# A change to a kernel

A Trainium2 kernel in Tile. Each change is traced through the code before it is run; then its result is given, and at the end why.

## The inputs

The reference program's inputs, by name, type and shape:

~~~text
x: float32 [8, 256, 512]
ctx_2048: float32 [8, 256, 512]
mask_1x1xSxS2_fc1: float32 [1, 1, 256, 256]
mask_Bx1xSxS2_ff1: float32 [8, 1, 256, 256]
L0_xattn_w_q: float32 [512, 512]
L0_xattn_w_k: float32 [512, 512]
L0_xattn_w_v: float32 [512, 512]
L0_xattn_w_o: float32 [512, 512]
L0_xattn_alpha: float32 []
L1_xattn_Wqkv0: float32 [3072, 256]
L1_xattn_Wqkv1: float32 [3072, 256]
L1_xattn_Winj0: float32 [3072, 256]
L1_xattn_Winj1: float32 [3072, 256]
L1_xattn_Wo: float32 [256, 1024]
L1_xattn_bo: float32 [256]
L1_xattn_r_w_bias: float32 [16, 64]
L2_xattn_ln1_s: float32 [512]
L2_xattn_ln1_b: float32 [512]
L2_xattn_w_qkv: float32 [512, 1536]
L2_xattn_b_qkv: float32 [1536]
L2_xattn_w_ao: float32 [512, 512]
L2_xattn_b_ao: float32 [512]
L2_xattn_ln2_s: float32 [512]
L2_xattn_ln2_b: float32 [512]
L2_xattn_w_q: float32 [512, 512]
L2_xattn_b_q: float32 [512]
L2_xattn_w_kv: float32 [512, 1024]
L2_xattn_b_kv: float32 [1024]
L2_xattn_w_co: float32 [512, 512]
L2_xattn_b_co: float32 [512]
L2_xattn_ln3_s: float32 [512]
L2_xattn_ln3_b: float32 [512]
L2_xattn_w1: float32 [512, 2048]
L2_xattn_b1: float32 [2048]
L2_xattn_w2: float32 [2048, 512]
L2_xattn_b2: float32 [512]
L3_xattn_ln1_w: float32 [512]
L3_xattn_ln1_b: float32 [512]
L3_xattn_ln2_w: float32 [512]
L3_xattn_ln2_b: float32 [512]
L3_xattn_maa_x: float32 [512]
L3_xattn_maa_w1: float32 [512, 160]
L3_xattn_maa_w2: float32 [5, 32, 512]
L3_xattn_maa_stack: float32 [1, 5, 512]
L3_xattn_time_decay: float32 [512]
L3_xattn_td_w1: float32 [512, 64]
L3_xattn_td_w2: float32 [64, 512]
L3_xattn_u: float32 [32, 16, 1]
L3_xattn_Wr: float32 [512, 512]
L3_xattn_Wk: float32 [512, 512]
L3_xattn_Wv: float32 [512, 512]
L3_xattn_Wg: float32 [512, 512]
L3_xattn_Wo: float32 [512, 512]
L3_xattn_gn_w: float32 [512]
L3_xattn_gn_b: float32 [512]
L3_xattn_ffn_maa_k: float32 [512]
L3_xattn_ffn_maa_r: float32 [512]
L3_xattn_Wfk: float32 [512, 512]
L3_xattn_Wfr: float32 [512, 512]
L3_xattn_Wfv: float32 [512, 512]
~~~

## The kernel

This version passes the check below. Parts that the changes do not touch are left out, as marked.

~~~python
import math
from contextlib import ExitStack
from itertools import chain
import numpy as _np
import concourse.bass as bass
import concourse.tile as tile
from concourse import mybir
from concourse._compat import with_exitstack
from concourse.masks import make_identity
F32 = mybir.dt.float32
F32R = mybir.dt.float32r
AF = mybir.ActivationFunctionType
# ... lines 13 to 16 left out
P = 128
SH = 256
H = 512
class K:
# ... lines 21 to 24 left out
    def hi(self, eng, dst, src):
        nc = self.nc
        if eng == "a":
            nc.scalar.copy(dst, src)
        elif eng == "v":
            nc.vector.tensor_copy(dst, src)
        else:
            nc.gpsimd.tensor_scalar(dst, src, 1.0, 1.0, ALU.mult, ALU.mult)
    def lo(self, eng, dst, src, hi):
        nc = self.nc
        e = nc.vector if eng == "v" else nc.gpsimd
        e.tensor_tensor(dst, src, hi.bitcast(F32), ALU.subtract)
    def split(self, hi, lo, src, e1="a", e2="v"):
        self.hi(e1, hi, src)
        self.lo(e2, lo, src, hi)
# ... lines 40 to 45 left out
def layer0(k, B, ident, xn, xT, cT, wq, wk, wv, woT, alpha, zout):
    tc, nc = k.tc, k.nc
    scale = 1.0 / math.sqrt(H)
    with ExitStack() as ctx:
        wp = ctx.enter_context(tc.tile_pool(name="l0w", bufs=1, reuse_waits="tile"))
# ... lines 51 to 55 left out
        with tc.tile_pool(name="l0s", bufs=2, reuse_waits="tile") as sp:
            for (a, b, dh, dl) in ((wk, wq, MTh, MTl), (wv, woT, WVh, WVl)):
                hl = []
                for nm, src in (("a", a), ("b", b)):
                    f = sp.tile([P, 4, H], F32, tag="wf", name="wf")
                    nc.sync.dma_start(f, src.rearrange("(c p) h -> p c h", p=P))
                    h_ = sp.tile([P, 4, H], F32R, tag="wh" + nm, name="wh")
                    l_ = sp.tile([P, 4, H], F32R, tag="wl" + nm, name="wl")
# ... lines 64 to 71 left out
        ip = ctx.enter_context(tc.tile_pool(name="l0i", bufs=2, reuse_waits="tile"))
        sp = ctx.enter_context(tc.tile_pool(name="l0t", bufs=2, reuse_waits="tile"))
        s2 = ctx.enter_context(tc.tile_pool(name="l0sm", bufs=3, reuse_waits="tile"))
        pp = ctx.enter_context(tc.tile_pool(name="l0p", bufs=2, space=PSUM, reuse_waits="tile"))
        for bp in range(B // 2):
            b0 = 2 * bp
            xc = {}
            for nm, src in (("c", cT), ("x", xT)):
# ... lines 80 to 82 left out
                h_ = ip.tile([P, 4, 2, SH], F32R, tag=nm + "h", name="inh")
                l_ = ip.tile([P, 4, 2, SH], F32R, tag=nm + "l", name="inl")
# ... lines 85 to 94 left out
            for bb in range(2):
                b = b0 + bb
                uh = sp.tile([P, 2, H], F32R, name="uh"); ul = sp.tile([P, 2, H], F32R, name="ul")
                for st in range(2):
                    ps = gp.tile([P, H], F32, tag="g", name="g")
                    sl = slice(st * P, st * P + P)
                    k.mm3(ps, [(ch[:, c, bb, sl], cl[:, c, bb, sl], WVh[:, c], WVl[:, c]) for c in range(4)])
                    k.split(uh[:, st], ul[:, st], ps)
                S = pp.tile([P, 2, SH], F32, tag="S", name="S")
                for it in range(2):
                    sl = slice(it * P, it * P + P)
# ... lines 106 to 108 left out
                nb = s2.tile([P, 2], F32, name="nb")
                nc.vector.tensor_scalar(nb, mx, -scale, None, ALU.mult)
                sm = s2.tile([P, 2], F32, name="sm")
# ... lines 112 to 118 left out
                T = pp.tile([P, 2, SH], F32, tag="T", name="T")
# ... lines 120 to 124 left out
                xr = s2.tile([P, 2, H], F32, name="xr")
                nc.sync.dma_start(xr, xn[b].rearrange("(t p) h -> p t h", p=P))
                z = s2.tile([P, 2, H], F32, name="z")
                for it in range(2):
                    ps = gp.tile([P, H], F32, tag="g", name="g")
                    sl = slice(it * P, it * P + P)
# ... lines 131 to 133 left out
def layer1(k, B, ident, z, u, w, woT, bo, rwb, zout):
    tc, nc = k.tc, k.nc
    NP = 8
    NU = (B // 2) * NP
    ET = mybir.EngineType
    with ExitStack() as ctx:
        E = ctx.enter_context
# ... lines 141 to 146 left out
        with tc.tile_pool(name="l1zz", bufs=1, reuse_waits="tile") as zzp:
            zz = zzp.tile([64, 512], F32, name="zz")
            nc.vector.memset(zz, 0.0)
            for i in range(2):
                for bb in range(2):
                    for h in range(2):
                        r = 64 + 2 * bb + h
                        nc.scalar.copy(X2s[i][64:128, bb, h], zz)
                        nc.vector.tensor_scalar(K2s[i][64:128, bb, h], ident[64:128, r:r + 1].broadcast_to((64, 512)), -1.0, None, ALU.mult)
        xp = pool(name="l1x", bufs=2)
# ... lines 157 to 160 left out
        bot = op.tile([P, 2], F32, name="bot", bufs=1); nc.sync.dma_start(bot, bo)
# ... lines 162 to 166 left out
        sm = pool(name="l1s", bufs=2)
# ... lines 168 to 172 left out
        U, A, posts = {}, {}, []
# ... lines 174 to 178 left out
        def acts(bp, q):
            d = A[bp]
            f, c = d["f", q], q % 2
            h_ = zp.tile([P, 2, 512], F32R, tag=f"{q}h", name="zh")
            l_ = zp.tile([P, 2, 512], F32R, tag=f"{q}l", name="zl")
            k.split(h_, l_, f, "a", "v" if q % 2 or bp == 0 else "p")
            d[q] = h_, l_
            if q == 0:
                d["acc"] = ap_.tile([P, 2, 2, 512], F32, tag="acc", name="acc")
            if q < 2:
                nc.scalar.activation(d["acc"][:, c], f, AF.Identity, bias=bot[:, c:c + 1])
# ... lines 190 to 192 left out
        def weights(un, t, eng="pp"):
# ... lines 194 to 196 left out
            for i in range(2):
                k.split(wh[:, i], wl[:, i], wf[:, i], *eng)
            U[un]["w", t] = wh, wl
        def gemm(un, t, i, part):
# ... lines 201 to 214 left out
            if i == 0:
                if t == 0:
                    d["X1"], d["X2"] = xp.tile([P, 2, 2, 512], F32R, tag="X1", name="X1"), X2s[un % 2]
                elif t == 1:
                    d["K1"], d["K2"] = xp.tile([P, 2, 2, 512], F32R, tag="K1", name="K1"), K2s[un % 2]
                else:
                    d["VT"] = vp.tile([P, 2, 512], F32, tag="VT", name="VT", bufs=1)
            bias = lambda h: rb[h * 64:h * 64 + 64, un % NP:un % NP + 1]
            def act():
                if t == 2:
                    nc.scalar.copy(d["VT"][:, :, hs], ps)
                for h in range(2 if t < 2 else 0):
                    src = ps[h * 64:h * 64 + 64]
                    if t == 0:
                        nc.scalar.activation(d["X1"][0:64, :, h, hs], src, AF.Identity, bias=bias(h))
                    else:
                        nc.scalar.copy(d["K1"][0:64, :, h, hs], src)
            def rest():
                for h in range(2):
                    src = ps[h * 64:h * 64 + 64]
                    if t == 0:
                        nc.vector.scalar_tensor_tensor(d["X1"][64:128, :, h, hs], src, bias(h), d["X1"][0:64, :, h, hs].bitcast(F32), ALU.add, ALU.subtract)
                    else:
                        nc.vector.tensor_tensor(d["K2"][0:64, :, h, hs], src, d["K1"][0:64, :, h, hs].bitcast(F32), ALU.subtract)
                if i == 1:
                    a_, b_ = (d["X2"][0:64], d["X1"][0:64]) if t == 0 else (d["K1"][64:128], d["K1"][0:64])
                    for bb in range(2):
                        k.hi("p", a_[:, bb], b_[:, bb].bitcast(F32))
            posts.append((act, rest if t < 2 else None))
        def turn_v(un, bb):
# ... lines 245 to 248 left out
            v = d["V", bb] = vp.tile([P, 4, P], F32, tag="V", name="V")
            posts.append((lambda: nc.scalar.copy(v, ps), None))
        def row_max(un, m):
            d = U[un]
            bb, h, it = m // 2 % 2, m % 2, m // 4
            if m == 0:
                d["mc"] = sm.tile([P, 4, 4], F32, name="mc")
            ps = p_s.tile([P, 512], F32, tag="s", name="s")
            nc.tensor.matmul(ps, d["X1"][:, bb, h, it * P:it * P + P], d["K1"][:, bb, h], start=True, stop=True)
            nc.vector.tensor_reduce(d["mc"][:, it, 2 * bb + h:2 * bb + h + 1], ps, AX.X, ALU.max)
        def max_rows(un):
            d = U[un]
            pm = p_s.tile([4, 512], F32, tag="s", name="pm")
            for it in range(4):
                nc.tensor.transpose(pm[:, it * P:it * P + P], d["mc"][:, it], ident)
            for bb in range(2):
                for h in range(2):
                    nc.scalar.copy(d["X2"][64:68, bb, h], pm)
        def probs(un, s):
# ... lines 268 to 271 left out
                d["P", s // 2] = ppl.tile([P, 2, 512], F32, tag="P", name="Pt")
# ... lines 273 to 275 left out
            ins = nc.scalar.activation(d["P", s // 2][:, h], ps, AF.Exp, scale=0.125)
            if un == NU - 1 and s >= 12:
                k.mark["a" if s < 15 else "a2"] = getattr(ins, "ins", ins)
        def pv(un, g):
            d = U[un]
            bb, j = divmod(g, 4)
            if j == 0:
                d["pav"] = p_a.tile([P, 512], F32, tag="av", name="pav")
            pav, Pt = d["pav"], d["P", g]
            for h in range(2):
                nc.tensor.matmul(pav[h * 64:h * 64 + 64], d["V", bb][:, j, h * 64:h * 64 + 64], Pt[:, h], start=(j == 0), stop=(j == 3))
            if j == 1:
                d["Q", bb] = ppl.tile([P, 2, 512], F32, tag="Q", name="Q", bufs=2)
                ins = nc.vector.tensor_tensor(d["Q", bb], d["P", g - 1], Pt, ALU.add)
                if un == NU - 1 and bb == 1:
                    k.mark["v"] = getattr(ins, "ins", ins)
            elif j > 1:
                nc.vector.tensor_tensor(d["Q", bb], d["Q", bb], Pt, ALU.add)
            if j == 3:
                av = d["av", bb] = ap_.tile([P, 512], F32, tag="av", name="av", bufs=3)
                posts.append((lambda: nc.scalar.copy(av, pav), None))
# ... lines 297 to 299 left out
        def wo_split(un):
            wo = U[un]["wo"] = [op.tile([P, SH], F32R, tag=n, name=n) for n in ("woh", "wol")]
            k.split(*wo, U[un]["wof"], "p", "p")
        def sums(un):
# ... lines 304 to 307 left out
            def spread():
                ss = ap_.tile([P, 512], F32, tag="av", name="ss", bufs=3)
                nc.scalar.copy(ss, ps)
# ... lines 311 to 313 left out
                rr = sm.tile([P, 16], F32, tag="rr", name="rr")
                nc.sync.dma_start(rr, d1.rearrange("r (q c) -> (r q) c", c=16))
                d["rr"] = rr
            posts.append((spread, None))
        def sums2(un):
            d = U[un]
            r2 = sm.tile([P, 16], F32, tag="r2", name="r2")
# ... lines 321 to 327 left out
        def sums_now(un, bb):
# ... lines 329 to 333 left out
            r = sm.tile([P, 8], F32, tag="r2", name="r2")
            nc.vector.reciprocal(r, ps)
            D = ppl.tile([P, 2, 512], F32, tag="P", name="D")
            for h in range(2):
                for it in range(4):
                    nc.vector.tensor_scalar(D[:, h, it * P:it * P + P], ident, r[:, 4 * h + it:4 * h + it + 1], None, ALU.mult)
# ... lines 340 to 346 left out
        def heads(un, bb, eng="ap"):
            d = U[un]
            an = d["av", bb]
            nc.vector.tensor_tensor(an, an, d["r", bb], ALU.mult)
            d["a", bb] = [ap_.tile([P, 512], F32R, tag=n, name=n, bufs=1) for n in ("ah", "al")]
            k.split(*d["a", bb], an, *eng)
        def outproj(un, bb, ot):
# ... lines 354 to 358 left out
            posts.append((lambda: nc.vector.tensor_tensor(acc[:, ot, bb], acc[:, ot, bb], po, ALU.add), None))
        def centre(bp, bb):
# ... lines 361 to 366 left out
            def post():
                for ot in range(2):
                    x = acc[:, ot, bb]
                    ins = nc.vector.tensor_tensor(x, x, ps, ALU.subtract)
# ... lines 371 to 373 left out
            posts.append((None, post))
        def variance(bp, bb):
# ... lines 376 to 380 left out
            if bb == 0:
                d["va"] = sm.tile([P, 8], F32, tag="va", name="va", bufs=1)
            posts.append((None, lambda: nc.vector.tensor_copy(d["va"][:, 4 * bb:4 * bb + 4], ps)))
        def deviation(bp):
            va = A[bp]["va"]
            nc.scalar.activation(va, va, AF.Sqrt, bias=k.eps)
            nc.vector.reciprocal(va, va)
        def spread_dev(bp, bb):
            d = A[bp]
            D = d["D", bb] = ppl.tile([P, 2, 4, P], F32, tag="P", name="D")[:, 0]
            for it in range(4):
                nc.vector.tensor_scalar(D[:, it], ident, d["va"][:, 4 * bb + it:4 * bb + it + 1], None, ALU.mult)
        def normed(bp, bb):
# ... lines 394 to 396 left out
            def post():
                for ot in range(2):
                    x = d["acc"][:, ot, bb]
                    nc.vector.tensor_tensor(x, x, ps.rearrange("p q c -> p (q c)"), ALU.mult)
                nc.sync.dma_start(zout[2 * bp + bb].rearrange("(t p) l -> p t l", p=P), d["acc"][:, :, bb])
            posts.append((None, post))
# ... lines 403 to 416 left out
        for un in range(-1, NU + 1):
# ... lines 418 to 421 left out
            for s in range(16):
                todo, posts = posts, []
                for f, _ in todo:
                    if f:
                        f()
                if s < 7:
                    for _, f in todo:
                        if f:
                            f()
                if prv and s == 0:
                    pv(un - 1, 7)
                    posts.pop()[0]()
# ... lines 434 to 452 left out
                if cur and s >= 2 and s % 2 == 0:
                    pv(un, s // 2 - 1)
                if s >= 7:
                    for _, f in todo:
                        if f:
                            f()
                if prv and not end:
                    if s == 1:
                        sums(un - 1)
# ... lines 462 to 528 left out
def ln_rows(k, pool, dst, src, n):
    nc = k.nc
    mv = pool.tile([P, n, 2], F32, tag="mv", name="mv")
    for i in range(n):
        st = pool.tile([P, 6], F32, tag="st", name="st")
        nc.vector.bn_stats(st, src[i])
        nc.vector.bn_aggr(mv[:, i], st)
    sd = pool.tile([P, n], F32, tag="sd", name="sd")
    nc.scalar.activation(sd, mv[:, :, 1], AF.Sqrt, bias=k.eps)
    rd = pool.tile([P, n], F32, tag="rd", name="rd")
    nc.vector.reciprocal(rd, sd)
    for i in range(n):
        nc.vector.tensor_scalar(dst[i], src[i], mv[:, i, 0:1], rd[:, i:i + 1], ALU.subtract, ALU.mult)
def attention(k, B, ident, xin, xout, wq, wk, wv, wo, bq, bk, bv, bo, lns, lnb, mask, kvT):
    tc, nc = k.tc, k.nc
    HD = 32
    scale = 1.0 / math.sqrt(HD)
    self_kv = kvT is None
    NB = B // 2
    with ExitStack() as ctx:
        E = ctx.enter_context
        sp = E(tc.tile_pool(name="atp", bufs=4, reuse_waits="tile"))
        ip = E(tc.tile_pool(name="ati", bufs=1, reuse_waits="tile"))
        sm = E(tc.tile_pool(name="atm", bufs=4, reuse_waits="tile"))
        cp = E(tc.tile_pool(name="atc", bufs=1, reuse_waits="tile"))
        hl = E(tc.tile_pool(name="ath", bufs=1, reuse_waits="tile"))
        cp2 = E(tc.tile_pool(name="atd", bufs=1, reuse_waits="tile"))
        qp = E(tc.tile_pool(name="atq", bufs=2, reuse_waits="tile"))
        xp = E(tc.tile_pool(name="atx", bufs=2, reuse_waits="tile"))
        pg = E(tc.tile_pool(name="atg", bufs=2, space=PSUM, reuse_waits="tile"))
        p_s = E(tc.tile_pool(name="ats", bufs=2, space=PSUM, reuse_waits="tile"))
        p_a = E(tc.tile_pool(name="ata", bufs=1, space=PSUM, reuse_waits="tile"))
        S, masks = {}, {}
        def load_in(bp):
            d = S[bp] = {}
# ... lines 564 to 579 stand in the diff
            nc.sync.dma_start(t, a.broadcast_to((P, H)))
            return t
        def col(nm, a):
            t = cp2.tile([P, 4], F32, name=nm)
            nc.sync.dma_start(t, a)
            return t
        s_, b_ = row("lns", lns), row("lnb", lnb)
        def pre(eng, ins):
            if eng in k.mark:
                tc.add_manual_dep(k.mark[eng], getattr(ins, "ins", ins).name, mybir.DependencyInfo(mybir.DependencyClass.NoSync, mybir.DependencyReason.DATA))
        def weight(name, src):
            h_, l_ = [(cp2 if name == "wv" else cp).tile([P, 4, H], F32R, name=name + e) for e in "hl"]
            s3 = src.rearrange("(c p) n -> p c n", p=P)
            for c0 in (0, 2):
                f = sp.tile([P, 2, H], F32, tag="T", name="wst")
                nc.sync.dma_start(f, s3[:, c0:c0 + 2])
                for c in (c0, c0 + 1):
                    ins = nc.scalar.copy(h_[:, c], f[:, c - c0])
                    if name != "wv":
                        pre("a", ins)
                    k.lo("v" if name == "wv" else "p", l_[:, c], f[:, c - c0], h_[:, c])
            return h_, l_
        W = {}
        def stats(bp, tks):
            d = S[bp]
            if "mv" not in d:
                d["mv"] = sm.tile([P, 4, 2], F32, tag="mv", name="mv", bufs=2)
            for tk in tks:
                st = sm.tile([P, 6], F32, tag="st", name="st")
                for ins in (nc.vector.bn_stats(st, d["xi"][:, tk]), nc.vector.bn_aggr(d["mv"][:, tk], st)):
                    if bp == 0:
                        pre("v", ins)
            if 3 in tks:
                d["sd"] = sm.tile([P, 4], F32, tag="sd", name="sd", bufs=2)
                ins = nc.scalar.activation(d["sd"], d["mv"][:, :, 1], AF.Sqrt, bias=k.eps)
                if bp == 0:
                    pre("a2", ins)
        def norm(bp, tks):
            d = S[bp]
            if 0 in tks:
                d["rd"] = sm.tile([P, 4], F32, tag="rd", name="rd", bufs=2)
                nc.vector.reciprocal(d["rd"], d["sd"])
            rd = d["rd"]
            for tk in tks:
                x = d["xi"][:, tk]
                ins = nc.vector.tensor_scalar(x, x, d["mv"][:, tk, 0:1], rd[:, tk:tk + 1], ALU.subtract, ALU.mult)
                if bp == 0:
                    pre("v2", ins)
                nc.gpsimd.tensor_tensor(x, x, s_, ALU.mult)
                nc.gpsimd.tensor_tensor(x, x, b_, ALU.add)
        def turn(bp, tk):
            d = S[bp]
            if tk == 0:
                d["x"] = [hl.tile([P, 4, 512], F32R, tag=n, name=n) for n in ("xh", "xl")]
                if self_kv:
                    d["kv"] = d["x"]
            ps = pg.tile([P, 4, P], F32, tag="g", name="g")
            for c in range(4):
# ... lines 638 to 651 stand in the diff
            os_ = slice(t * P, t * P + P)
            ps = pg.tile([P, 2, SH], F32, tag="g", name="g")
            k.mm3(ps, [(W[nm][0][:, c, os_], W[nm][1][:, c, os_], xh[:, c], xl[:, c]) for c in range(4)])
            T = d[nm, t] = qp.tile([96, 2, 4, SH], F32R, tag=nm, name=nm)
            bias = q_ if nm == "q" else k_
            r0 = 64 if nm == "q" else 32
            def act():
                for h in range(4):
                    hs = slice(32 * h, 32 * h + 32)
                    nc.scalar.activation(T[0:32, :, h], ps[hs], AF.Identity, bias=bias[hs, t:t + 1])
            def rest():
                for h in range(4):
                    hs = slice(32 * h, 32 * h + 32)
# ... lines 665 to 678 stand in the diff
            sl = slice(tk * P, tk * P + P)
            ps = pg.tile([P, H], F32, tag="g", name="g")
            for c in range(4):
                nc.tensor.matmul(ps, d["av", c][:, sl], W["o"][:, c], start=(c == 0), stop=(c == 3))
# ... lines 683 to 695 stand in the diff
            ps = d["S", u] = p_s.tile([P, 2, 2, SH], F32, tag="S", name="S")
            for h2 in range(2):
                for it in range(2):
                    h = 2 * hp + h2
                    nc.tensor.matmul(ps[:, h2, it], d["q", t][:, bb, h, it * P:it * P + P], d["k", t][:, bb, h], start=True, stop=True)
# ... lines 701 to 719 stand in the diff
            nc.vector.reciprocal(r, d["sums", u])
            for i in range(4):
                sl = d["T", u][:, i // 2, i % 2]
                nc.gpsimd.tensor_scalar(sl, sl, r[:, i:i + 1], 1.0, ALU.mult, ALU.mult)
        def flip(u, h2):
            d = S[u[0]]
            Tp = p_a.tile([P, 2, SH], F32, tag="T", name="Tp")
# ... lines 727 to 734 stand in the diff
                return
            d = S[bp]
            if bb == 0:
                d["av", t] = xp.tile([P, 512], F32, tag="av", name="av", bufs=7)
            pa = p_a.tile([P, SH], F32, tag="av", name="pa")
            for jt in range(2):
                for h in range(4):
                    o = t * P + 32 * h
                    nc.tensor.matmul(pa[32 * h:32 * h + 32], d["v", 2 * bb + jt][:, o:o + 32], d["PT", (bp, t, bb, h // 2), h % 2][:, jt],
                                     start=(jt == 0), stop=(jt == 1), tile_position=(0, 32 * h))
            nc.scalar.activation(d["av", t][:, bb * SH:bb * SH + SH], pa, AF.Identity, bias=v_[:, t:t + 1])
# ... lines 746 to 792 stand in the diff
                if r in (-3, 1, 5, 9):
                    todo.append(qk(bp, (r + 3) // 4, "k"))
                if r in (-2, 0, 2, 4):
                    todo.append(value(bp, r // 2 + 1))
                o = (20, 21, 22, 23) if last else (20, 22, 24, 30)
                if r + 2 in o:
# ... lines 799 to 811 stand in the diff
    with ExitStack() as ctx:
        E = ctx.enter_context
        cp = E(tc.tile_pool(name="mlc", bufs=1, reuse_waits="tile"))
        st = E(tc.tile_pool(name="mlst", bufs=3, reuse_waits="tile"))
        xp = E(tc.tile_pool(name="mlx", bufs=1, reuse_waits="tile"))
        sm = E(tc.tile_pool(name="mlm", bufs=4, reuse_waits="tile"))
        hp = E(tc.tile_pool(name="mlh", bufs=3, reuse_waits="tile"))
        pg = E(tc.tile_pool(name="mlg", bufs=4, space=PSUM, reuse_waits="tile"))
        p_o = E(tc.tile_pool(name="mlo", bufs=1, space=PSUM, reuse_waits="tile"))
        rows = lambda x, bp: x[2 * bp:2 * bp + 2].rearrange("b (t p) e -> p (b t) e", p=P)
        X, W1, W2, q_ = {}, {}, {}, []
        def load(dst, src):
            if q_:
                with tc.issue_after(q_[-1]):
                    ins = nc.sync.dma_start(dst, src)
            else:
                ins = nc.sync.dma_start(dst, src)
            q_.append(getattr(ins, "ins", ins))
        def load_in(bp):
            X["xi"] = xp.tile([P, 4, H], F32, tag="xi", name="xi")
            load(X["xi"], rows(xin, bp))
        def normed(bp):
            ln_rows(k, sm, [X["xi"][:, tk] for tk in range(4)], [X["xi"][:, tk] for tk in range(4)], 4)
        def turn(bp, tk):
            if tk == 0:
                X[bp] = [xp.tile([P, 4, 512], F32R, tag=n, name=n, bufs=2) for n in ("xh", "xl")]
            ps = pg.tile([P, 4, P], F32, tag="g", name="g")
            for c in range(4):
                nc.tensor.transpose(ps[:, c], X["xi"][:, tk, c * P:c * P + P], ident)
            xa = hp.tile([P, 4, P], F32, tag="gl", name="xa", bufs=2)
            for c in range(4):
                nc.scalar.activation(xa[:, c], ps[:, c], AF.Identity, bias=b_[:, c:c + 1], scale=s_[:, c:c + 1])
            k.split(X[bp][0][:, :, tk * P:tk * P + P], X[bp][1][:, :, tk * P:tk * P + P], xa, "p", "v")
        load_in(0)
# ... lines 846 to 851 left out
        def weight1(q):
            W1[q] = [cp.tile([P, 4, 512], F32R, name=f"w1{e}{q}") for e in "hl"]
            for c0 in (0, 2):
                f = st.tile([P, 2, 512], F32, tag="w", name="wst")
                load(f, w1.rearrange("(c p) n -> p c n", p=P)[:, c0:c0 + 2, q * 512:q * 512 + 512])
                for c in (c0, c0 + 1):
                    k.split(W1[q][0][:, c], W1[q][1][:, c], f[:, c - c0], "a", "v")
        def weight2(f0):
            W2[f0] = [cp.tile([P, 2, H], F32R, name=f"w2{e}{f0}") for e in "hl"]
            f = st.tile([P, 2, 512], F32, tag="w", name="wst")
            load(f, w2.rearrange("(c p) n -> p c n", p=P)[:, 2 * f0:2 * f0 + 2])
            for c in range(2):
                k.split(W2[f0][0][:, c], W2[f0][1][:, c], f[:, c], "a", "p")
        weight1(0)
        normed(0)
        for tk in range(4):
# ... lines 868 to 870 left out
        for bp in range(NB):
            xh, xl = X[bp]
            po = [p_o.tile([P, H], F32, tag=f"o{tk}", name="po") for tk in range(4)]
            def second(f, hh, hl):
                wh, wl = (w[:, f % 2] for w in W2[f // 2])
                for tk in range(4):
                    sl = slice(tk * P, tk * P + P)
                    for q, (a, b) in enumerate(((hh, wh), (hh, wl), (hl, wh))):
                        nc.tensor.matmul(po[tk], a[:, sl], b, start=(f == 0 and q == 0), stop=(f == 15 and q == 2))
            prev = []
            for f in range(16):
# ... lines 882 to 886 left out
                nc.scalar.activation(g, ps, AF.Gelu_apprx_tanh, bias=b1t[:, f:f + 1])
                hh = hp.tile([P, 512], F32R, tag="hh", name="hh")
                hl = hp.tile([P, 512], F32R, tag="hl", name="hl")
                k.split(hh, hl, g, "v", "v")
                prev.append((f, hh, hl))
# ... lines 892 to 904 left out
                if f == 6:
                    xr = xp.tile([P, 4, H], F32, tag="xr", name="xr")
                    load(xr, rows(xin, bp))
                    for tk in range(4):
                        nc.gpsimd.tensor_tensor(xr[:, tk], xr[:, tk], b2t, ALU.add)
            for q in prev:
                second(*q)
            for tk in range(4):
                nc.vector.tensor_tensor(xr[:, tk], xr[:, tk], po[tk], ALU.add)
                nc.scalar.dma_start(rows(xout, bp)[:, tk], xr[:, tk])
def shift(k, dst, xa, st):
    nc = k.nc
    nc.vector.tensor_tensor(dst[:, :, 1:], xa[:, :, :SH - 1], xa[:, :, 1:], ALU.subtract)
    nc.vector.tensor_tensor(dst[:, :, 0], st, xa[:, :, 0], ALU.subtract)
def pmul(k, dst, a, b, op=ALU.mult):
    k.nc.gpsimd.tensor_tensor(dst, a, b, op)
def layer3a(k, B, ident, xin, gout, oout, st0, s0, w):
    tc, nc = k.tc, k.nc
    with ExitStack() as ctx:
        E = ctx.enter_context
        cp = E(tc.tile_pool(name="tmc", bufs=1, reuse_waits="tile"))
        pg = E(tc.tile_pool(name="tmg", bufs=5, space=PSUM, reuse_waits="tile"))
        def const(nm, a):
            t = cp.tile(list(a.shape), F32, name=nm)
            nc.sync.dma_start(t, a)
            return t
        xp = E(tc.tile_pool(name="tmx", bufs=2, reuse_waits="tile"))
        ap_ = E(tc.tile_pool(name="tma", bufs=2, reuse_waits="tile"))
        bp_ = E(tc.tile_pool(name="tmb", bufs=3, reuse_waits="tile"))
        sm = E(tc.tile_pool(name="tms", bufs=4, reuse_waits="tile"))
# ... lines 935 to 937 left out
        def load_x(b):
            xi = xp.tile([P, 2, H], F32, tag="xi", name="xi")
# ... lines 940 to 945 left out
        rows = lambda n: w[n].rearrange("(c p) n -> p c n", p=P)
        m1 = const("m1", rows("maa_w1"))
        f = xp.tile([P, 2, H], F32, tag="xi", name="f3")
# ... lines 949 to 952 left out
        k.split(m2h[:, 0], m2l[:, 0], f[:, 0], "a", "v")
        k.split(m2h[0:32, 1], m2l[0:32, 1], f[0:32, 1], "a", "v")
        t1 = const("t1", rows("td_w1"))
        t2 = const("t2w", w["td_w2"])
        WR = {n: const(n, rows(n)) for n in ("Wv", "Wk", "Wr", "Wg")}
# ... lines 958 to 960 left out
        S, later = {}, []
        def mix(b, j):
            q, r0 = divmod(32 * j, P)
            rs = slice(r0, r0 + 32)
            (xxh, xxl), out = S[b]["xx"], []
            for c2 in range(2):
                ps = pg.tile([P, 2, SH], F32, tag="g", name="g")
                for e in range(2):
                    cs = slice((2 * c2 + e) * P, (2 * c2 + e) * P + P)
                    for i, (a, b_) in enumerate(((m2h, xxh), (m2h, xxl), (m2l, xxh))):
                        nc.tensor.matmul(ps[:, e], a[rs, q, cs], b_[rs, q], start=(i == 0), stop=(i == 2), tile_position=(r0, 0))
                out.append(ps)
            S[b]["ps", j] = out
        def mixed(b, j):
            d, x = S[b], ap_.tile([P, 4, SH], F32, tag="mx", name="mx", bufs=3)
            for c in range(4):
                nc.vector.scalar_tensor_tensor(x[:, c], d["ps", j][c // 2][:, c % 2], ms[:, j, c:c + 1], d["sx"][:, c], ALU.add, ALU.mult)
            for c2 in range(2):
                cc = slice(2 * c2, 2 * c2 + 2)
                pmul(k, x[:, cc], x[:, cc], d["xa"][:, cc], ALU.add)
# ... lines 981 to 989 left out
        def keep(b, nm, n, j, c2):
            if c2 == 0:
                S[b][nm] = ap_.tile([P, 4, SH], F32, tag=nm, name=nm)
            nc.scalar.copy(S[b][nm][:, 2 * c2:2 * c2 + 2], project(b, n, j, c2))
        def proj(b, r):
# ... lines 995 to 999 left out
            elif r == -5:
                xi = d["xi"]
                ln_rows(k, sm, [xi[:, it] for it in range(2)], [xi[:, it] for it in range(2)], 2)
            elif r == -4:
                xi, xa = d["xi"], ap_.tile([P, 4, SH], F32, name="xa")
                d["xa"] = xa
                for it in range(2):
# ... lines 1007 to 1009 left out
                    for c in range(4):
                        nc.scalar.activation(xa[:, c, it * P:it * P + P], ps[:, c], AF.Identity, bias=lnb[:, c:c + 1], scale=lnw[:, c:c + 1])
            elif r == -3:
                xa, sx = d["xa"], ap_.tile([P, 4, SH], F32, name="sx")
                d["sx"] = sx
                nc.vector.tensor_tensor(sx[:, :, 1:], xa[:, :, :SH - 1], xa[:, :, 1:], ALU.subtract)
                nc.vector.tensor_tensor(sx[:, :, 0], stt[:, b], xa[:, :, 0], ALU.subtract)
                x = ap_.tile([P, 4, SH], F32, tag="mx", name="mx", bufs=3)
                for c in range(4):
                    nc.vector.scalar_tensor_tensor(x[:, c], sx[:, c], mx_[:, c:c + 1], xa[:, c], ALU.mult, ALU.add)
                d["xt"] = []
                for q, (o0, n) in enumerate(((0, 128), (128, 32))):
# ... lines 1022 to 1024 left out
                    t = xp.tile([P, SH], F32, tag="t", name="t")
                    nc.scalar.activation(t[:n], ps[:n], AF.Tanh)
                    d["xt"].append(t)
            elif r == -2:
# ... lines 1029 to 1031 left out
                for q, n in ((0, 128), (1, 32)):
                    k.split(xxh[:n, q], xxl[:n, q], d["xt"][q][:n], "a", "v")
# ... lines 1034 to 1039 left out
            elif r == 1:
# ... lines 1041 to 1043 left out
                later.append((d["vv"].rearrange("(c p) t -> p c t", p=P), d["v"]))
# ... lines 1045 to 1055 left out
            elif r == 5:
# ... lines 1057 to 1060 left out
                d["xw"] = xp.tile([P, SH], F32, tag="t", name="t")
                nc.scalar.activation(d["xw"][:64], ps[:64], AF.Tanh)
                keep(b, "r", "Wr", 3, 1)
            elif r == 6:
                wT = d["w"] = ap_.tile([P, 4, SH], F32, name="wT")
                for c2 in range(2):
# ... lines 1067 to 1070 left out
                    for e in range(2):
                        c = 2 * c2 + e
                        nc.scalar.activation(wT[:, c], ps[:, e], AF.Exp, bias=td[:, c:c + 1])
                nc.scalar.activation(wT, wT, AF.Exp, scale=-1.0)
            if r in (6, 7):
                if r == 6:
                    d["g"] = xp.tile([P, 4, SH], F32, tag="g", name="g", bufs=1)
                nc.scalar.activation(d["g"][:, 2 * (r - 6):2 * (r - 6) + 2], project(b, "Wg", 4, r - 6), AF.Silu)
                if r == 7:
                    later.append((gout[b].rearrange("(c p) t -> p c t", p=P), d["g"]))
        def load_A(b, c):
            A = S[b]["A", c] = bp_.tile([P, 16, SH], F32, tag="A", name="A", bufs=3)
# ... lines 1083 to 1085 left out
        def kv(b, c, q):
            A = S[b]["A", c][:, 8 * q:8 * q + 8]
            pmul(k, A, A, S[b]["k"][:, c].unsqueeze(1).broadcast_to((P, 8, SH)))
        def bonus(b, c):
            d = S[b]
            rw = d["rw", c] = p_r.tile([P, 2, SH], F32, tag="rw", name="rw")
            nc.scalar.copy(rw[:, 0], d["r"][:, c])
            nc.scalar.copy(rw[:, 1], d["w"][:, c])
            ruk = xp.tile([P, SH], F32, tag="ruk", name="ruk")
            nc.vector.scalar_tensor_tensor(ruk, rw[:, 0], u_[:, c:c + 1], d["k"][:, c], ALU.mult, ALU.mult)
# ... lines 1096 to 1098 left out
        def scan(b, c, q):
            d = S[b]
            A = d["A", c][:, 8 * q:8 * q + 8]
            r_, w_, s_ = d["rw", c][:, 0], d["rw", c][:, 1], d["s"][:, c, 8 * q:8 * q + 8]
            nc.vector.scalar_tensor_tensor(A[:, :, 0], s_, d["w"][:, c, 0:1], A[:, :, 0], ALU.mult, ALU.add)
            for j in range(8):
                nc.vector.tensor_tensor_scan(A[:, j], w_, A[:, j], 0.0, ALU.mult, ALU.add)
            R = d["R", c, q] = bp_.tile([P, 8, SH], F32, tag="R", name="R", bufs=2)
            nc.vector.tensor_scalar(R[:, :, 0], s_, d["r"][:, c, 0:1], None, ALU.mult)
            nc.vector.tensor_tensor(R[:, :, 1:], A[:, :, :SH - 1], r_[:, 1:].unsqueeze(1).broadcast_to((P, 8, SH - 1)), ALU.mult)
        def reduce(b, c, q):
            d = S[b]
            if q == 0:
                d["po", c] = p_o.tile([P, SH], F32, tag="o", name="po")
                cv = d["cv", c] = xp.tile([P, SH], F32, tag="cv", name="cv")
                nc.vector.tensor_tensor(cv, d["v"][:, c], d["pc", c], ALU.mult)
# ... lines 1115 to 1118 left out
            if q == 1:
                for g in range(4):
                    nc.tensor.matmul(po[32 * g:32 * g + 32], pm[:, g], cv, start=False, stop=True, tile_position=(0, 32 * g))
                oT = d["oT", c] = xp.tile([P, SH], F32, tag="oT", name="oT")
                nc.scalar.copy(oT, po)
        def store(b, c):
# ... lines 1125 to 1127 left out
            if c == 0:
                S[b]["on"] = xp.tile([P, 2, H], F32, tag="xi", name="on")
            on = S[b]["on"]
            for it in range(2):
                nc.scalar.copy(on[:, it, c * P:c * P + P].rearrange("p (h m g) -> p h m g", h=8, m=4), pt[:, it].rearrange("p (g m h) -> p h m g", h=8, m=4))
            if c == 3:
                later.append((oout[b].rearrange("(t p) e -> p t e", p=P), on))
        unit = lambda n: (n // 8, n % 8 // 2, n % 2)
        E(tc.manual_schedule(engines={mybir.EngineType.Pool, mybir.EngineType.DVE, mybir.EngineType.PE}))
        NS = 8 * B
        for n in range(-14, NS + 3):
            if -4 <= n < NS - 4 and n % 2 == 0:
                load_A(*unit(n + 4)[:2])
            if -2 <= n < NS - 2:
                kv(*unit(n + 2))
            while later:
                nc.gpsimd.dma_start(*later.pop(0))
            if 0 < n <= NS:
                reduce(*unit(n - 1))
            if 1 < n <= NS + 1 and n % 2 == 1:
                store(*unit(n - 2)[:2])
            if -1 <= n < NS - 1 and n % 2 == 1:
                bonus(*unit(n + 1)[:2])
# ... lines 1151 to 1154 left out
            if 0 <= n < NS:
                scan(*unit(n))
def layer3b(k, B, ident, xin, gin, oin, xout, st0, w):
    tc, nc = k.tc, k.nc
    NB = B // 2
    with ExitStack() as ctx:
        E = ctx.enter_context
        pool = lambda **a: E(tc.tile_pool(reuse_waits="tile", **a))
        cp = pool(name="cmc", bufs=1)
        xp = pool(name="cmx", bufs=2)
        wp = pool(name="cmw", bufs=1)
        yp = pool(name="cmy", bufs=2)
        sm = pool(name="cms", bufs=4)
        pf = pool(name="cmf", bufs=3, space=PSUM)
        pg = pool(name="cmg", bufs=5, space=PSUM)
        S = {}
        def load(bp, tk):
            d = S.setdefault(bp, {})
            b, ts_ = 2 * bp + tk // 2, slice(tk % 2 * P, tk % 2 * P + P)
            o = d["o", tk] = xp.tile([P, 32, 16], F32, tag="og", name="og", bufs=3)
            nc.sync.dma_start(o.rearrange("p h j -> p (h j)"), oin[b, ts_])
            gT = d["g", tk] = xp.tile([P, 4, P], F32, tag="gT", name="gT", bufs=3)
            nc.sync.dma_start(gT, gin[b].rearrange("(c p) t -> p c t", p=P)[:, :, ts_])
            if tk == 0:
                d["x1"] = xp.tile([P, 4, H], F32, tag="x1", name="x1")
            nc.sync.dma_start(d["x1"][:, tk], xin[b, ts_])
        for tk in range(2):
            load(0, tk)
        def const(nm, a):
            t = cp.tile(list(a.shape), F32, name=nm)
# ... lines 1185 to 1188 left out
        rows = lambda n: w[n].rearrange("(c p) n -> p c n", p=P)
        Wo = const("Wo", rows("Wo"))
        WR = {}
        def weight(n):
            h_ = wp.tile([P, 4, H], F32R, name=n + "h")
            l_ = wp.tile([P, 4, H], F32R, name=n + "l")
            for c0 in (0, 2):
                f = xp.tile([P, 2, H], F32, tag="wst", name="wst")
                nc.sync.dma_start(f, rows(n)[:, c0:c0 + 2])
                for c in range(2):
                    k.split(h_[:, c0 + c], l_[:, c0 + c], f[:, c], "a", "p")
                yield
            WR[n] = h_, l_
            yield
        def norm(bp, tk):
            d = S[bp]
            o, gT = d["o", tk], d["g", tk]
            bc = lambda a: a.unsqueeze(2).broadcast_to((P, 32, 16))
            mu = sm.tile([P, 32], F32, tag="mu", name="mu")
            nc.vector.tensor_reduce(mu, o, AX.X, ALU.add)
            nc.vector.tensor_scalar(mu, mu, 1.0 / 16, None, ALU.mult)
            nc.vector.tensor_tensor(o, o, bc(mu), ALU.subtract)
            sq = xp.tile([P, 32, 16], F32, tag="sq", name="sq")
            nc.scalar.activation(sq, o, AF.Square)
            va = sm.tile([P, 32], F32, tag="va", name="va")
            nc.vector.tensor_reduce(va, sq, AX.X, ALU.add)
            nc.scalar.activation(va, va, AF.Sqrt, bias=k.eps, scale=1.0 / 16)
            rv = sm.tile([P, 32], F32, tag="rv", name="rv")
            nc.vector.reciprocal(rv, va)
            nc.vector.tensor_tensor(o, o, bc(rv), ALU.mult)
            of = o.rearrange("p h j -> p (h j)")
            ps = pf.tile([P, 4, P], F32, tag="f", name="f")
            for c in range(4):
                nc.tensor.transpose(ps[:, c], of[:, c * P:c * P + P], ident)
            y = d["y", tk] = xp.tile([P, 4, P], F32, tag="y", name="y")
            for c in range(4):
                nc.scalar.activation(y[:, c], ps[:, c], AF.Identity, bias=gb[:, c:c + 1], scale=gw[:, c:c + 1])
            pmul(k, y, y, gT)
# ... lines 1227 to 1300 left out
        for bp in range(NB):
# ... lines 1302 to 1306 left out
def tile_kernel(ctx, tc, *aps):
    a = dict(zip(_ORDER, aps))
    B = 8
    nc = tc.nc
    k = K(tc)
    cp = ctx.enter_context(tc.tile_pool(name="const", bufs=1))
# ... lines 1313 to 1332 left out
def _layouts(i):
# ... lines 1334 to 1341 left out
    B = x.shape[0]
# ... lines 1343 to 1374 left out
def kernel(**inputs):
# ... lines 1376 to 1382 left out
    for name, v in _layouts(inputs).items():
# ... lines 1384 to 1386 left out
        args.append(nc.dram_tensor(f"in_{name}_dram", v.shape, _mybir.dt.from_np(v.dtype), kind="ExternalInput").ap())
    _ORDER.append("out")
    args.append(nc.dram_tensor("out_0_dram", (8, SH, H), F32, kind="ExternalOutput").ap())
# ... lines 1390 to 1393 left out
~~~

## The check

Each version is built for the chip and then run in the instruction-level simulator with its race detector on. The run must end, and the outputs must be finite and agree with the reference within bounds. A version can fail by a data race, a semaphore race, a deadlock, NaN or inf, wrong values, a read of memory that it has not written, or a refusal by the build. The simulator fills memory that was never written with NaN and refuses most reads of bytes that still belong to an earlier tile. Tile gives a tile its slot at its first write; tiles of one tag take their slots in the order in which the code first writes them, while other ready work may be reordered; a deadlock over slots is found when the kernel is built.

## Change 1, to the kernel above

~~~diff
--- before.py
+++ after.py
@@ -564,16 +564,18 @@
             xi = d["xi"] = ip.tile([P, 4, H], F32, tag="xi", name="xi")
             for bb in range(2):
                 nc.sync.dma_start(xi[:, 2 * bb:2 * bb + 2], xin[2 * bp + bb].rearrange("(t p) e -> p t e", p=P))
-        def get_mask(b):
+        def load_mask(b):
             key = b if mask.shape[0] > 1 else 0
             if key not in masks:
-                n = 2 if mask.shape[0] > 1 else 1
-                m = xp.tile([P, 2, SH], F32, tag="mk", name="mk", bufs=n)
+                m = xp.tile([P, 2, SH], F32, tag="mk", name="mk", bufs=min(2, mask.shape[0]))
                 nc.sync.dma_start(m, mask[key].rearrange("(t p) j -> p t j", p=P))
-                c = xp.tile([P, 2, SH], F32, tag="mc", name="mc", bufs=n)
-                nc.gpsimd.tensor_scalar(c, m, 1.0, 10000.0 / scale, ALU.subtract, ALU.mult)
-                masks[key] = (m, c)
-            return masks[key]
+                masks[key] = [m]
+            masks[b] = masks[key]
+        def mask_term(b):
+            if len(masks[b]) == 1:
+                c = xp.tile([P, 2, SH], F32, tag="mc", name="mc", bufs=min(2, mask.shape[0]))
+                nc.vector.tensor_scalar(c, masks[b][0], 1.0, 10000.0 / scale, ALU.subtract, ALU.mult)
+                masks[b].append(c)
         load_in(0)
         def row(nm, a):
             t = ip.tile([P, H], F32, name=nm)
@@ -638,14 +640,14 @@
                 nc.tensor.transpose(ps[:, c], d["xi"][:, tk, c * P:c * P + P], ident)
             sl = slice(tk * P, tk * P + P)
             h_, l_ = d["x"][0][:, :, sl], d["x"][1][:, :, sl]
-            return lambda: k.hi("a", h_, ps), lambda: k.lo("v", l_, ps, h_)
+            return "now", lambda: k.hi("a", h_, ps), lambda: k.lo("v", l_, ps, h_)
         def load_kv(bp, c):
             d = S[bp]
             if c == 0:
                 d["kv"] = [xp.tile([P, 4, 2, SH], F32R, tag=n, name=n, bufs=1).rearrange("p c b s -> p c (b s)") for n in ("kh", "kl")]
             f = xp.tile([P, 2, SH], F32, tag="kf", name="kf")
             nc.sync.dma_start(f, kvT[2 * bp:2 * bp + 2, c * P:c * P + P].rearrange("b p s -> p b s"))
-            return None, lambda: k.split(d["kv"][0][:, c], d["kv"][1][:, c], f.rearrange("p b s -> p (b s)"), "p", "p")
+            return "kv", None, lambda: k.split(d["kv"][0][:, c], d["kv"][1][:, c], f.rearrange("p b s -> p (b s)"), "p", "p")
         def qk(bp, t, nm):
             d = S[bp]
             xh, xl = d["x"] if nm == "q" else d["kv"]
@@ -665,14 +667,14 @@
                     nc.vector.scalar_tensor_tensor(T[r0:r0 + 32, :, h], ps[hs], bias[hs, t:t + 1], T[0:32, :, h].bitcast(F32), ALU.add, ALU.subtract)
                 for bb in range(2):
                     k.hi("p", T[96 - r0:128 - r0, bb], T[0:32, bb].bitcast(F32))
-            return act, rest
+            return "qk", act, rest
         def value(bp, tk):
             d = S[bp]
             sl = slice(tk * P, tk * P + P)
             ps = pg.tile([P, H], F32, tag="g", name="g")
             k.mm3(ps, [(d["kv"][0][:, c, sl], d["kv"][1][:, c, sl], W["v"][0][:, c], W["v"][1][:, c]) for c in range(4)])
             V = d["v", tk] = xp.tile([P, H], F32, tag="V", name="V", bufs=6)
-            return lambda: nc.scalar.copy(V, ps), None
+            return "v", lambda: nc.scalar.copy(V, ps), None
         def outproj(bp, tk):
             d = S[bp]
             b, r0 = 2 * bp + tk // 2, tk % 2 * P
@@ -683,13 +685,13 @@
             xr = d["xr", tk]
             def post():
                 nc.vector.tensor_tensor(xr, xr, ps, ALU.add)
-                nc.scalar.dma_start(xout[b, r0:r0 + P], xr)
-            return None, post
+                nc.sync.dma_start(xout[b, r0:r0 + P], xr)
+            return "o", None, post
         def load_xr(bp, tk):
             b, r0 = 2 * bp + tk // 2, tk % 2 * P
             xr = S[bp]["xr", tk] = xp.tile([P, H], F32, tag="xr", name="xr")
             nc.sync.dma_start(xr, xin[b, r0:r0 + P])
-            return None, lambda: nc.gpsimd.tensor_tensor(xr, xr, bot, ALU.add)
+            return "xr", None, lambda: nc.gpsimd.tensor_tensor(xr, xr, bot, ALU.add)
         def scores(u):
             bp, t, bb, hp = u
             d = S[bp]
@@ -701,19 +703,22 @@
         def soft(u):
             bp, t, bb, hp = u
             d = S[bp]
-            m, c = get_mask(2 * bp + bb)
+            m, c = masks[2 * bp + bb]
             T = d["T", u] = sp.tile([P, 2, 2, SH], F32, tag="T", name="T")
             nc.vector.tensor_tensor(T, d["S", u], m.unsqueeze(1).broadcast_to((P, 2, 2, SH)), ALU.mult)
             mx = sm.tile([P, 4], F32, tag="mx", name="mx")
             for i in range(4):
                 sl = T[:, i // 2, i % 2]
                 nc.vector.tensor_tensor_reduce(sl, sl, c[:, i % 2], 1.0, -3.0e38, ALU.add, ALU.max, mx[:, i:i + 1])
-            nb = sm.tile([P, 4], F32, tag="nb", name="nb")
+            nb = d["nb", u] = sm.tile([P, 4], F32, tag="nb", name="nb")
             nc.vector.tensor_scalar(nb, mx, -scale, None, ALU.mult)
-            sums = d["sums", u] = sm.tile([P, 4], F32, tag="sums", name="sums")
-            for i in range(4):
-                sl = T[:, i // 2, i % 2]
-                nc.scalar.activation(sl, sl, AF.Exp, bias=nb[:, i:i + 1], scale=scale, accum_out=sums[:, i:i + 1])
+        def expo(u, rows):
+            d = S[u[0]]
+            if 0 in rows:
+                d["sums", u] = sm.tile([P, 4], F32, tag="sums", name="sums")
+            for i in rows:
+                sl = d["T", u][:, i // 2, i % 2]
+                nc.scalar.activation(sl, sl, AF.Exp, bias=d["nb", u][:, i:i + 1], scale=scale, accum_out=d["sums", u][:, i:i + 1])
         def scale_p(u):
             d = S[u[0]]
             r = sm.tile([P, 4], F32, tag="r", name="r")
@@ -727,8 +732,8 @@
             for jt in range(2):
                 for it in range(2):
                     nc.tensor.transpose(Tp[:, jt, it * P:it * P + P], d["T", u][:, h2, it, jt * P:jt * P + P], ident)
-            PT = d["PT", u, h2] = xp.tile([P, 2, SH], F32, tag="PT", name="PT", bufs=6)
-            nc.scalar.copy(PT, Tp)
+            d["PT", u, h2] = xp.tile([P, 2, SH], F32, tag="PT", name="PT", bufs=6)
+            return lambda: nc.scalar.copy(d["PT", u, h2], Tp)
         def pv(u):
             bp, t, bb, hp = u
             if hp == 0:
@@ -746,47 +751,62 @@
         unit = lambda n: (n // 16, n % 16 // 4, n % 4 // 2, n % 2)
         NS = 16 * NB
         posts = []
-        for n in range(-13, NS + 13):
+        for n in range(-13, NS + 9):
             if n == -4:
                 ET = mybir.EngineType
                 E(tc.manual_schedule(engines={ET.PE, ET.DVE, ET.Pool, ET.Activation, ET.SP}))
-            todo = []
-            for f, _ in posts:
-                if f:
-                    f()
+            todo, none = [], lambda *_: None
+            ex = (lambda *r: expo(unit(n - 2), r)) if 2 <= n < NS + 2 else none
+            fl = (lambda h2: flip(unit(n - 4), h2)) if 4 <= n < NS + 4 else (lambda h2: none)
             if 0 <= n < NS:
                 scores(unit(n))
-            if 2 < n <= NS + 2:
-                flip(unit(n - 3), 0)
-            if 0 < n <= NS:
+            f0 = fl(0)
+            for f in posts:
+                if f[0] == "now":
+                    f[1]()
+                    f[2]()
+            ex(0, 1)
+            f0()
+            for f in posts:
+                if f[0] != "now" and f[1]:
+                    f[1]()
+            ex(2, 3)
+            if 1 <= n < NS + 1:
                 soft(unit(n - 1))
-            if 1 < n <= NS + 1:
-                scale_p(unit(n - 2))
-            for _, f in posts:
-                if f:
-                    f()
+            if 3 <= n < NS + 3:
+                scale_p(unit(n - 3))
+            for f in posts:
+                if f[0] != "now" and f[2]:
+                    f[2]()
             for bp in range(NB):
                 r = n - 16 * bp
                 last = bp == NB - 1
-                if r == -13 and bp > 0:
+                first = bp == 0
+                if r == -19:
                     load_in(bp)
-                if r == -13 and bp == 0:
+                if r == -13 and first:
                     W["q"] = weight("wq", wq)
                     W["k"] = weight("wk", wk)
                     q_, k_, v_ = col("bq", bq), col("bk", bk), col("bv", bv)
-                if r in (-12, -11):
-                    stats(bp, (0, 1) if r == -12 else (2, 3))
-                if -10 <= r < -6:
-                    norm(bp, (r + 10,))
-                if r == -6 and bp == 0:
+                st = (-12, -11) if first else (-15, -14)
+                if r in st:
+                    stats(bp, (0, 1) if r == st[0] else (2, 3))
+                st = (-10, -9, -8, -7) if first else (-13, -11, -9, -7)
+                if r in st:
+                    norm(bp, (st.index(r),))
+                if r == -6 and first:
                     W["v"] = weight("wv", wv)
                     W["o"] = cp2.tile([P, 4, H], F32, name="wot")
                     nc.sync.dma_start(W["o"], wo.rearrange("(c p) n -> p c n", p=P))
                     bot = cp2.tile([P, H], F32, name="bot")
                     nc.sync.dma_start(bot, bo.broadcast_to((P, H)))
-                if not self_kv and -8 <= r < -4:
-                    todo.append(load_kv(bp, r + 8))
+                if r in (-1, 1):
+                    load_mask(2 * bp + (r + 1) // 2)
+                if r in (0, 2):
+                    mask_term(2 * bp + r // 2)
                 if r in (-6, -5):
+                    if not self_kv:
+                        todo += [load_kv(bp, 2 * r + 12), load_kv(bp, 2 * r + 13)]
                     todo += [turn(bp, 2 * r + 12), turn(bp, 2 * r + 13)]
                 if r in (-4, -1, 3, 7):
                     todo.append(qk(bp, (r + 5) // 4, "q"))
@@ -799,13 +819,12 @@
                     todo.append(load_xr(bp, o.index(r + 2)))
                 if r in o:
                     todo.append(outproj(bp, o.index(r)))
-            if 2 < n <= NS + 2:
-                flip(unit(n - 3), 1)
-            if 3 < n <= NS + 3:
-                pv(unit(n - 4))
+            fl(1)()
+            if 5 <= n < NS + 5:
+                pv(unit(n - 5))
             posts = todo
-        for _, f in posts:
-            f()
+        for f in posts:
+            f[2]()
 def mlp(k, B, ident, xin, xout, w1, b1, w2, b2, lns, lnb):
     tc, nc = k.tc, k.nc
     NB = B // 2
~~~

### Trace

1. Hunks in order.
- (a) `get_mask` becomes `load_mask` (DMA into tag `mk`) and `mask_term` (tag `mc`, now on `nc.vector`).
- (b) `turn`, `load_kv`, `qk`, `value`, `outproj` and `load_xr` return a label plus two callables; turns are labelled `"now"`.
- (c) The store in `outproj` moves from `nc.scalar.dma_start` to `nc.sync.dma_start`; it reads tag `xr`.
- (d) `soft` loses its exponentials to `expo`, with `d["nb", u]` carrying the bias.
- (e) `flip` returns its PSUM copy as a callable (tags `T` in `p_a`, `PT`).
- (f) The main loop: range to NS+9, scores first, exponential at n-2, scaling at n-3, flip at n-4, pv at n-5. `load_in` moves to r == -19, stats and norm are spread for later pairs, and kv loads come in twos.
- (g) The tail loop calls `f[2]()`.

With B = 8: NB = 4, NS = 64, n runs from -13 to 72.

2. Masks. Does `m, c = masks[2 * bp + bb]` always find two entries? `load_mask` runs at r = -1 and 1, `mask_term` at r = 0 and 2. The first `soft` for bb = 0 is at r = 1, and for bb = 1 (unit 2) at r = 3. With one shared mask, `masks[b] = masks[key]` aliases the list and the length test skips a second append. With eight masks and two slots, mask 2bp is last read by unit 13 at r = 14, and its slot is reloaded at r = 15. Mask 2bp+1 is last read at r = 16 and reloaded at r = 17. The DVE operands are SBUF fp32 with immediates, which is legal.

3. The T chain. Unit u: scores at u, soft at u+1, expo at u+2, scale_p at u+3, flip at u+4. Tag `T` in `sp` has 4 slots. At iteration n `soft` allocates for unit n-1, the fifth tile back being unit n-5, whose flips were in iteration n-1. Four live tiles fit exactly. `sums` is first written in `ex(0, 1)`, which creates it because 0 is in rows; `ex(2, 3)` reuses it, and the reciprocal comes one iteration later. `nb` lives two iterations in four slots. Score PSUM has two tiles: unit n-2's was read by `soft` in iteration n-1, before scores(n).

4. Flip and PT. `p_a` tag `T` has one slot. `f0 = fl(0)` issues transposes, `f0()` copies on ACT, and `fl(1)()` transposes and copies at the end. Each copy precedes the next transposes in program order. `none` accepts any arguments, so `none()` is harmless. For odd u, pv at n = u+5 reads the four PT tiles of u-1 and u, while u+1's two were written in that iteration: six live, `bufs=6`. The next PT write is at u+6, after pv(u).

5. V and av. V tiles 0 and 1 are last read at r = 18 (unit 13); the copy needing a released slot comes at r = 19. av t=3 gets its bb=1 half at the end of r = 20, but `outproj(bp, 0)` was issued earlier in r = 20. Does it read unwritten columns? tk = 0 takes columns 0:128, filled by unit 13 at r = 18. tk = 2 comes at r = 22 or later, so the second half is present by then. av holds seven: (bp+1, t=3) comes at r = 34, after outproj(3) at r = 30.

6. The `pg` tag, two slots. Two turns at r = -6 are evacuated by the `"now"` entries at r = -5 before the next two. Coinciding cases are value 3 at r = 4 with the previous pair's outproj at r = 20, and value 0 at r = -2 with one at r = 30: two each. No iteration makes three.

7. Inputs. `load_in(1)` at n = -3 overwrites the single `xi`, last read by transposes at n = -5. Stats for bp = 1 are at n = 1, 2 and norm at 3, 5, 7, 9; turns are at 10, 11. `load_in(2)` at n = 13 follows. `kf` has two slots: loads at r = -6, Pool splits in the next iteration's posts, then the next two loads. kh/kl are rewritten from r = 11 of the previous pair, after its last k product at r = 9.

8. `xr`, where the queue changed. The tile is `xp.tile([P, H], F32, tag="xr", name="xr")` with no `bufs`, so the pool's 2 applies. For ordinary pairs o = (20, 22, 24, 30): loads at r = 18, 20, 22, 28. Post of outproj 0 runs at r = 21 and stores xr0 before the third load at r = 22. That order holds on SP.

9. For the last pair o = (20, 21, 22, 23). Loads are at r = 18, 19, 20, 21 (n = 66, 67, 68, 69). `outproj(3, 0)` is issued at n = 68, and its post executes at n = 69. Does the third load have a slot? At n = 68 xr0 and xr1 occupy both. The third load, `nc.sync.dma_start(xr, xin[b, r0:r0 + P])`, is xr2's first write, so it must have xr0's slot. xr0's last reader is `nc.sync.dma_start(xout[b, r0:r0 + P], xr)`, written at n = 69.

10. May the store overtake the load? From n = -4 the code holds `tc.manual_schedule` with `ET.SP` in its engines, so SP issues in the written order: load xr2, then store xr0. The Trainium skill's DMA page says that DMA engines do not wait on semaphores: the issuing sequencer does, before dispatch. SP thus stops at load xr2 until store xr0 has finished, and that store stands behind it on SP. In the version before, the store sat on ACT's queue, whose work at n = 69 needs no third xr load, so the SP wait resolved. The new queue closes a cycle.

11. Could another slot open? xr1 is stored at n = 70, later still. Earlier pairs' tiles are gone: bp = 2's outproj 3 is at n = 62, stored at n = 63, and xr0 and xr1 were loaded after that. Nothing else releases tag `xr`. The cycle arises in every attention call, whether `self_kv` or not.

12. Remaining: the tail. n = 72 runs the post of outproj 3 (r = 23, n = 71); its todo is empty, so the final `f[2]()` loop has nothing to do. The lines defining `manual_schedule` are not printed; its name and its engine set carry the reading of program order.

13. Weighing. Masks, softmax pipeline, PSUM and kv all close. The one fault is the slot cycle on SP in the last pair: the third `xr` load waits on a store queued behind it. It depends on no timing and concerns slots, so the build is expected to report a deadlock before any value is computed.

Verdict before the run: it deadlocks (chance of passing: 5 in 100).

### Result

The version deadlocked.

~~~text
DeadlockException: Deadlock detected!
Tile xi_18002 (needed by I-18003, InstDMACopy from kernel.py::566) is waiting for a slot of tag 'xi' (without tag= or offset=, a tile's tag is its name) of pool 'ati' (bufs=1); all of that tag's slots are held by xi_17826.
Tile xr_17737 (needed by I-17738, InstDMACopy from kernel.py::693) is waiting for a slot of tag 'xr' (without tag= or offset=, a tile's tag is its name) of pool 'atx' (bufs=2); all of that tag's slots are held by xr_17699, xr_17727.
If the tiles on a line above must be live at the same time, raise bufs= for their tag or give some of them another tag.
  line 1409, in kernel: with _tile.TileContext(nc) as tc:
~~~

## Trying a fix

Steps 9 and 10 found this fault. `xr_17737` is the last pair's xr2, its load `I-17738` is the third; `xr_17699` and `xr_17727` are xr0 and xr1. The `xi_18002` line is likely downstream. Loading one iteration ahead there puts each load behind the freeing store without another slot.

~~~diff
--- before.py
+++ after.py
@@ -816,6 +816,7 @@
                     todo.append(value(bp, r // 2 + 1))
                 o = (20, 21, 22, 23) if last else (20, 22, 24, 30)
-                if r + 2 in o:
-                    todo.append(load_xr(bp, o.index(r + 2)))
+                ahead = 1 if last else 2
+                if r + ahead in o:
+                    todo.append(load_xr(bp, o.index(r + ahead)))
                 if r in o:
                     todo.append(outproj(bp, o.index(r)))
~~~

The last pair's loads move to r = 19, 20, 21, 22. Stores of xr0 and xr1 are written in the posts of r = 21 and 22, before loads xr2 and xr3. Each bias addition still precedes its residual addition, and no memory is added. Ordinary pairs keep their order. The remaining risk is that the `xi` line names a separate fault in a following call, though the same load pattern passed the trace in step 7. Chance of passing: 84 in 100.

The patched version passed the check.

The pass confirms that the slot cycle on `xr` is gone and that the check finds no second fault behind it; the `xi` wait went with it. The patched version was not run on a chip. The patch cures the fault: stores stay on SP with two slots. It gives up one iteration of load lead for all four of the last pair's loads, though the first two had free slots. Another mend, the store back on `nc.scalar`, was not run.

## Why change 1 failed

The deciding rule, from the code's written order and the message: on a manually ordered engine, a tile's first write must not need a slot that a later instruction of that engine frees. In the kernel before the change the store was on `nc.scalar`, outside SP's queue, so the waiting load did not hold it back.

On a chip. The build stops while the instructions are being ordered, so no program exists and nothing reaches a chip.

The trace in hindsight. Steps 9 and 10 decided it, and they hold: the last pair's loads at n = 66 to 69 against two slots, and the first store at n = 69 behind the third load on SP.

Step 10 rests on a reading of `manual_schedule`, whose definition is not printed, as step 12 admits; the reported deadlock and the pass of the patched version bear that reading out. The trace did not foresee the message's line about tag `xi`, which is likely a consequence. It named no second fault. The patched version moves only the last pair's `xr` loads, so the closures of steps 2 to 7 are untouched by it, consistent with its pass.

To carry over. When a store moves onto a manually ordered queue that also issues loads into the same tag, list loads and stores in written order and count slots for each loop variant, the last pair's tighter spacing included. Each load that needs a recycled slot must be written after the store on that queue that frees it.
